# A change to a kernel

A Trainium2 kernel in raw Bass. Each change is traced through the code before it is run; then its result is given, and at the end why.

## The inputs

From the reference program:

~~~python
kernel_name = 'mk_decoder_postln_d1_seqx_r4_6172a6'
~~~

The reference program's inputs, by name, type and shape:

~~~text
x: float32 [1, 2048, 256]
ctx_1024: float32 [1, 1601, 256]
L0_attn_u: float32 [256, 16]
L0_attn_v: float32 [256, 16]
L0_attn_decay_logit: float32 [16]
L0_attn_alpha_logit: float32 [16]
L0_attn_k_base_gate_logit: float32 []
L0_attn_k_base_kernel: float32 [4]
L0_attn_proj_w: float32 [256, 256]
L0_attn_proj_b: float32 [256]
L0_attn_norm1_w: float32 [256]
L0_attn_norm2_w: float32 [256]
L0_attn_mlp_w1: float32 [256, 1024]
L0_attn_mlp_b1: float32 [1024]
L0_attn_mlp_w2: float32 [1024, 256]
L0_attn_mlp_b2: float32 [256]
L0_xattn_Wq: float32 [256, 256]
L0_xattn_Wk: float32 [256, 256]
L0_xattn_Wv: float32 [256, 256]
L0_xattn_gru_wi: float32 [768, 256]
L0_xattn_gru_wh: float32 [768, 256]
L0_xattn_gru_bi: float32 [768]
L0_xattn_gru_bh: float32 [768]
L0_xattn_slot_norm_w: float32 [256]
L0_xattn_input_norm_w: float32 [256]
L0_ffn_router_w: float32 [256, 8]
L0_ffn_router_b: float32 [8]
L0_ffn_expert_bias: float32 [8]
L0_ffn_w1: float32 [8, 256, 1024]
L0_ffn_b1: float32 [8, 1024]
L0_ffn_w2: float32 [8, 1024, 256]
L0_ffn_b2: float32 [8, 256]
~~~

## The kernel

This version passes the check below. Parts that the changes do not touch are left out, as marked.

~~~python
from contextlib import ExitStack
import concourse.bass as bass
from concourse import mybir
F32 = mybir.dt.float32
F32R = mybir.dt.float32r
I32 = mybir.dt.int32
ALU = mybir.AluOpType
ACT = mybir.ActivationFunctionType
AX_X = mybir.AxisListType.X
P = 128
T = 2048
D = 256
DH = D // P
NT = T // P
CH = 512
NC = T // CH
TPC = CH // P
# ... lines 18 to 21 left out
F = 4 * D
FT = F // P
M = 1601
MT = -(-M // P)
MROWS = [min(P, M - m * P) for m in range(MT)]
ITERS = 3
NE = 8
# ... lines 29 to 33 left out
def bc(ap, axis, n):
    return ap.unsqueeze(axis).broadcast_to([*ap.shape[:axis], n, *ap.shape[axis:]])
# ... lines 36 to 46 left out
def rsqrt_steps(v, chain, y, x, tmp):
    chain.step(v.tensor_scalar(tmp.bitcast(I32), x.bitcast(I32), 1, None, ALU.logical_shift_right))
    chain.step(v.tensor_scalar(y.bitcast(I32), tmp.bitcast(I32), -1.0, RSQRT_MAGIC, ALU.mult, ALU.add))
    for _ in range(NEWTON):
# ... lines 51 to 57 left out
def decay_attention_and_mlp(nc, io, shared):
    ident, ones, sT = shared["ident"], shared["ones"], shared["sT"]
    with ExitStack() as ctx:
        def sb(name, shape, dt=F32):
            return ctx.enter_context(nc.sbuf_tensor(name, shape, dt))
        def sem(name):
            return ctx.enter_context(nc.semaphore(name))
        bank = [ctx.enter_context(nc.psum_tensor(f"a_bank{i}", [P, CH], F32)) for i in range(8)]
# ... lines 66 to 70 left out
        hT_hi = sb("a_hT_hi", [P, DH, 3 * CH], F32R)
        hT_lo = sb("a_hT_lo", [P, DH, 3 * CH], F32R)
        g32 = sb("a_g32", [P, 2, CH])
        g_hi = sb("a_g_hi", [P, FT, CH], F32R)
        g_lo = sb("a_g_lo", [P, FT, CH], F32R)
        w1_32 = sb("a_w1_32", [P, DH * F])
        w2_32 = n2[:].rearrange("p a t d -> p (a t d)")
        w1_hi = sb("a_w1_hi", [P, DH, F], F32R)
        w1_lo = sb("a_w1_lo", [P, DH, F], F32R)
        w2_hi = sb("a_w2_hi", [P, FT, D], F32R)
        w2_lo = sb("a_w2_lo", [P, FT, D], F32R)
# ... lines 82 to 84 left out
        cols = sb("a_cols", [P, 2 * DH + FT])
# ... lines 86 to 89 left out
        expo = sb("a_expo", [P, 2, NSUB + 1], I32)
# ... lines 91 to 126 left out
        def chunk(c):
            return slice(c * CH, (c + 1) * CH)
        PROJ_BANKS = (0, 1, 6, 7)
        block = ctx.enter_context(nc.Block())
        @block.sync
        def _(sp):
            sp.dma_start(x[:], io["x"].rearrange("(t p) d -> p t d", p=P)).then_inc(ld_x, 16)
            sp.wait_ge(ld_xT, 16)
            sp.dma_start(w1_32[:].rearrange("p (c f) -> p c f", c=DH),
                         io["mlp_w1"].rearrange("(c p) f -> p c f", p=P)).then_inc(ld_mlp, 16)
            sp.dma_start(w2_32.rearrange("p (c f) -> p c f", c=FT),
                         io["mlp_w2"].rearrange("(c p) f -> p c f", p=P)).then_inc(ld_mlp, 16)
            for c in range(NC):
                ts = slice(c * TPC, (c + 1) * TPC)
                sp.wait_ge(x1_ok, c + 1)
                sp.dma_start(io["x1"].rearrange("(t p) d -> p t d", p=P)[:, ts], h2[:, ts]).then_inc(x1_out, 16)
            sp.wait_ge(x1_out, 16 * NC)
        @block.gpsimd
        def _(pool):
# ... lines 146 to 192 left out
        @block.scalar
        def _(act):
            act.wait_ge(zeroed, 1)
            act.dma_start(sg[:, 0:R], io["decay"].partition_broadcast(P)).then_inc(ld_t, 16)
            act.dma_start(sg[:, R:2 * R], io["alpha"].partition_broadcast(P)).then_inc(ld_t, 16)
            act.dma_start(sg[64:64 + R, 2 * R:2 * R + 1], io["decay"].unsqueeze(1)).then_inc(ld_t, 16)
            act.dma_start(sg[:, 2 * R + 1:], io["gate"].partition_broadcast(P)).then_inc(ld_t, 16)
            act.dma_start(traw[:], io["taps"].partition_broadcast(P)).then_inc(ld_t, 16)
# ... lines 201 to 204 left out
            for i, name in enumerate(("norm1_w", "proj_b", "mlp_b2")):
                act.dma_start(rows[:, i], io[name].partition_broadcast(P)).then_inc(ld_w, 16)
# ... lines 207 to 238 left out
            def high_part(c):
                for h in range(DH):
                    act.wait_ge(hT_mm, DH * c + h + 1)
                    act.activation(hT_hi[:, h, chunk(c % 3)], bank[2 + (c % 2) * 2 + h][:], ACT.Copy,
                                   scale=cols[:, 2 + h:3 + h]).then_inc(hT_hi_ok, 1)
            def take_x1(c):
                for h in range(DH):
                    act.wait_ge(x1_mm, DH * c + h + 1)
                    act.activation(sT[:, h, chunk(c)], bank[2 + (c % 2) * 2 + h][:], ACT.Copy).then_inc(x1_sb, 1)
# ... lines 248 to 251 left out
            for c in range(NC):
                for f in range(FT):
                    n = c * FT + f
# ... lines 255 to 265 left out
        def low_part(v, c):
            for h in range(DH):
                v.wait_ge(hT_hi_ok, DH * c + h + 1)
                v.scalar_tensor_tensor(out=hT_lo[:, h, chunk(c % 3)], in0=bank[2 + (c % 2) * 2 + h][:],
                                       scalar=cols[:, 2 + h:3 + h], in1=hT_hi[:, h, chunk(c % 3)].bitcast(F32),
                                       op0=ALU.mult, op1=ALU.subtract).then_inc(hT_lo_ok, 1)
        @block.vector
        def _(v):
# ... lines 274 to 367 left out
            for c in range(NC):
                for f in range(FT):
                    n = c * FT + f
# ... lines 371 to 390 left out
        @block.tensor
        def _(pe):
# ... lines 393 to 472 left out
            for c in range(NC):
                pe.wait_ge(hT_lo_ok, DH * (c + 1))
                for f in range(FT):
                    n = c * FT + f
# ... lines 477 to 479 left out
                    for h in range(DH):
                        last = three_pass(pe, bank[6 + f % 2][:], w1_hi[:, h, fs], w1_lo[:, h, fs],
                                          hT_hi[:, h, chunk(c % 3)], hT_lo[:, h, chunk(c % 3)], h == 0, h == DH - 1)
# ... lines 483 to 489 left out
                for j in range(TPC):
# ... lines 491 to 493 left out
                    for f in range(FT):
                        pe.wait_ge(g_ok, c * FT + f + 1)
                        last = three_pass(pe, bank[t % 2][:, 0:D], g_hi[:, f, j * P:(j + 1) * P], g_lo[:, f, j * P:(j + 1) * P],
                                          w2_hi[:, f], w2_lo[:, f], f == 0, f == FT - 1)
# ... lines 498 to 500 left out
def cross_attention(nc, io, shared):
    ident, ones, sT = shared["ident"], shared["ones"], shared["sT"]
    HALF = T // 2
    G = 3 * D
    V_STEPS, v_steps = NC * (1 + RSQRT_STEPS) + MT * (NC + 2) + 2 + NC * DH * 2, []
    with ExitStack() as ctx:
        def sb(name, shape, dt=F32, stack=ctx):
            return stack.enter_context(nc.sbuf_tensor(name, shape, dt))
        def sem(name, stack=ctx):
# ... lines 510 to 519 stand in the diff
        wh_lo = sb("x_wh_lo", [P, DH, G], F32R)
        rs16 = sb("x_rs16", [P, MT])
        bias = sb("x_bias", [P, 4 * DH])
        def hs(h):
            return slice(h * P, (h + 1) * P)
        def chunk(c):
            return slice(c * CH, (c + 1) * CH)
        sn_hi = sb("x_sn_hi", [P, DH, T], F32R)
        sn_lo = sb("x_sn_lo", [P, DH, T], F32R)
        diag = sb("x_diag", [P, 2, CH])
# ... lines 530 to 536 left out
        class SlotNorm:
# ... lines 538 to 541 left out
            def squares(self, act, g, c):
                if self.reused(c):
                    act.wait_ge(stat_mm, g - 1)
                act.activation(self.sq[c % 2], sT[:, :, chunk(c)], ACT.Square).then_inc(sq_ok, 1)
# ... lines 546 to 570 left out
            def normed(self, v, g, c):
# ... lines 572 to 575 left out
                v.tensor_tensor(self.u32[c % 2], sT[:, :, chunk(c)], bc(bank[6 + c % 2], 1, DH), ALU.mult).then_inc(prod_ok, 1)
            def normed_hi(self, act, g, c):
                act.wait_ge(prod_ok, g + 1)
                act.activation(sn_hi[:, :, chunk(c)], self.u32[c % 2], ACT.Copy).then_inc(sn_hi_ok, 1)
            def normed_lo(self, v, g, c):
                v.wait_ge(sn_hi_ok, g + 1)
                v.tensor_tensor(sn_lo[:, :, chunk(c)], self.u32[c % 2], sn_hi[:, :, chunk(c)].bitcast(F32),
                                ALU.subtract).then_inc(sn_lo_ok, 1)
        with ExitStack() as pre:
            first_sq = sb("y_sq", [P, 2, DH, CH], stack=pre)
            first_u32 = sb("y_u32", [P, 2, DH, CH], stack=pre)
            first = SlotNorm([first_sq[:, i] for i in range(2)], [first_u32[:, i] for i in range(2)], first=True)
# ... lines 588 to 594 stand in the diff
        acc = sb("x_acc", [P, T])
# ... lines 596 to 602 stand in the diff
        U = [e[:, c].rearrange("p (h n) -> p h n", h=DH) for c in range(2)] + [room[:, DH * c:DH * (c + 1)] for c in range(2)]
        u_hi = [p_hi[:, i].rearrange("p (h n) -> p h n", h=DH) for i in range(2)]
        u_lo = [p_lo[:, i].rearrange("p (h n) -> p h n", h=DH) for i in range(2)]
        norm = SlotNorm(sq, u32)
        (score_mm, neg_ok, exp_ok, inv_ok, p_hi_ok, p_lo_ok, acc_ok, upd_mm) = (
            sem(n) for n in ("score_mm", "neg_ok", "exp_ok", "inv_ok", "p_hi_ok", "p_lo_ok", "acc_ok", "upd_mm"))
        (U_ok, s_hi_ok, s_lo_ok, row_mm, rdiag_ok, rbc_mm, u_ok, u_hi_ok, u_lo_ok) = (
# ... lines 610 to 613 left out
        Q = 2 * MT
        def turn(q):
            if q < MT - 1:
                return 0, q
            return {MT - 1: (1, 0), MT: (0, MT - 1)}.get(q, (1, q - MT))
        block = ctx.enter_context(nc.Block())
        @block.scalar
        def _(act):
            with act.Fori(0, ITERS) as it:
# ... lines 623 to 629 stand in the diff
                def slots_hi(c):
                    act.activation(sn_hi[:, :, chunk(c)], sT[:, :, chunk(c)], ACT.Copy).then_inc(s_hi_ok, 1)
                def take_updates(c):
                    b = 4 + DH * c if c < 2 else DH * (c - 2)
                    act.activation(U[c], psum[:, b:b + DH], ACT.Copy).then_inc(U_ok, 1)
                def updates_hi(c):
# ... lines 636 to 642 left out
                for m in range(MT):
                    n = MROWS[m]
                    if m == MT - 1:
                        weights_hi(MT - 1)
                    act.wait_ge(neg_ok, it * MT + m + 1)
                    if m == 0:
                        act.wait_ge(sn_lo_ok, it * NC + NC)
                    for half in range(2):
# ... lines 651 to 657 stand in the diff
                    act.wait_ge(inv_ok, it * MT + m + 1)
                    weights_hi(m if m < MT - 1 else MT)
                for m in range(1, MT):
                    weights_hi(MT + m)
                    if m == 2:
                        act.wait_ge(upd_mm, it * Q + MT + 1)
                        act.wait_ge(acc_ok, (it + 1) * MT * NC)
                        act.wait_ge(p_lo_ok, it * Q + MT + 1)
# ... lines 666 to 669 left out
                act.wait_ge(upd_mm, (it + 1) * Q)
                act.wait_ge(p_lo_ok, (it + 1) * Q)
# ... lines 672 to 691 left out
                        act.activation(z, bank[2], ACT.Sigmoid, bias=bias[:, DH + h:DH + h + 1]).then_inc(z_ok, 1)
                        act.wait_ge(arg_ok, it * GH + i + 1)
                        act.activation(new, arg, ACT.Tanh, bias=bias[:, 2 * DH + h:2 * DH + h + 1]).then_inc(n_ok, 1)
        @block.vector
        def _(v):
            with v.Fori(0, ITERS) as it:
# ... lines 698 to 704 stand in the diff
                        v.wait_ge(acc_ok, it * MT * NC + (m - 1) * NC + c + 1)
                        v.scalar_tensor_tensor(out=acc[0:n, chunk(c)], in0=src, scalar=inv[0:n, m, 2:3],
                                               in1=acc[0:n, chunk(c)], op0=ALU.mult, op1=ALU.add).then_inc(acc_ok, 1)
# ... lines 708 to 714 stand in the diff
                    v.scalar_tensor_tensor(out=p_lo[0:n, q % 2], in0=src, scalar=inv[0:n, m, 2:3],
                                           in1=p_hi[0:n, q % 2].bitcast(F32), op0=ALU.mult,
                                           op1=ALU.subtract).then_inc(p_lo_ok, 1)
                norm.rms(v, k, it * NC + NC - 1, NC - 1)
                for m in range(MT):
                    n = MROWS[m]
# ... lines 721 to 736 left out
                    v.wait_ge(exp_ok, it * Q + 2 * m + 2)
# ... lines 738 to 746 left out
                def slots_lo(c):
                    v.wait_ge(s_hi_ok, it * NC + c + 1)
                    v.tensor_tensor(sn_lo[:, :, chunk(c)], sT[:, :, chunk(c)], sn_hi[:, :, chunk(c)].bitcast(F32),
# ... lines 750 to 775 left out
                for c in range(NC):
# ... lines 777 to 779 left out
                    for h in range(DH):
                        i = c * DH + h
                        r, z, arg, new = (gates[i % 2][:, j] for j in range(4))
                        s = sT[:, h, chunk(c)]
# ... lines 784 to 791 left out
                        v.wait_ge(hr_ok, it * GH + i + 1)
                        v.wait_ge(in_mm, it * GH + i + 1)
                        v.tensor_tensor(arg, arg, bank[3], ALU.add).then_inc(arg_ok, 1)
                        v.wait_ge(n_ok, it * GH + i + 1)
                        k.step(v.tensor_tensor(s, s, new, ALU.subtract))
                        k.step(v.tensor_tensor(s, s, z, ALU.mult))
                        v.tensor_tensor(s, s, new, ALU.add).then_inc(s_ok, 1)
# ... lines 799 to 804 stand in the diff
                norm.add_squares(pool, it * NC + NC - 1, NC - 1)
                for c in range(NC - 1):
                    norm.add_squares(pool, (it + 1) * NC + c, c)
        @block.tensor
        def _(pe):
            with pe.Fori(0, ITERS) as it:
                def update(q):
                    half, m = turn(q)
                    n = MROWS[m]
                    pe.wait_ge(p_lo_ok, it * Q + q + 1)
                    for c in range(2):
                        for h in range(DH):
                            b = (4 if half == 0 else 0) + DH * c + h
                            last = three_pass(pe, bank[b], v_hi[0:n, m, hs(h)], v_lo[0:n, m, hs(h)],
                                              p_hi[0:n, q % 2, chunk(c)], p_lo[0:n, q % 2, chunk(c)], m == 0, m == MT - 1)
                    last.then_inc(upd_mm, 1)
                for m in range(MT):
                    n = MROWS[m]
                    ks = slice(m * P, m * P + n)
                    for c in range(NC):
# ... lines 825 to 830 left out
                        elif c % 2 == 0:
                            pe.wait_ge(exp_ok, it * Q + 2 * (m - 1) + c // 2 + 1)
                        for h in range(DH):
                            last = three_pass(pe, bank[c][0:n], kq_hi[:, h, ks], kq_lo[:, h, ks],
                                              sn_hi[:, h, chunk(c)], sn_lo[:, h, chunk(c)], h == 0, h == DH - 1)
# ... lines 836 to 838 left out
                pe.wait_ge(exp_ok, (it + 1) * Q)
# ... lines 840 to 844 left out
                for m in range(1, MT):
                    update(MT + m)
                    if m == 5:
                        pe.wait_ge(acc_ok, (it + 1) * MT * NC)
# ... lines 849 to 854 left out
                def gate(b, e_from, h, c, parts, counted):
                    cols = slice(e_from * D + h * P, e_from * D + (h + 1) * P)
                    slots = [(wh_hi, wh_lo, sn_hi[:, k, chunk(c)], sn_lo[:, k, chunk(c)], k) for k in range(DH)]
# ... lines 858 to 865 left out
                for c in range(NC):
                    after = (it + 1) * NC + c - 1
                    pe.wait_ge(s_lo_ok, it * NC + c + 1)
                    for h in range(DH):
# ... lines 870 to 874 left out
                        gate(0, 2, h, c, "s", hn_mm)
                        if i > 0:
                            pe.wait_ge(r_ok, it * GH + i)
                        gate(1, 0, h, c, "su", r_mm)
# ... lines 879 to 882 left out
                        gate(2, 1, h, c, "su", z_mm)
# ... lines 884 to 887 left out
                        gate(3, 2, h, c, "u", in_mm)
# ... lines 889 to 891 left out
def prepare_context(nc, io, ctx, bank, dest):
# ... lines 893 to 895 left out
    def sb(name, shape, dt=F32):
        return ctx.enter_context(nc.sbuf_tensor("y_" + name, shape, dt))
    def sem(name):
        return ctx.enter_context(nc.semaphore("y_" + name))
    cx = sb("cx", [P, MT, D])
    cxT = sb("cxT", [P, DH, M])
# ... lines 902 to 919 left out
    keys = [(h, c) for c in range(-(-M // CH)) for h in range(DH)]
    gru = [(h, n0, min(CH, G - n0)) for h in range(DH) for n0 in range(0, G, CH)]
    with nc.Block() as block:
        @block.sync
        def _(sp):
            for t, name in ((wq, "Wq"), (wk, "Wk"), (wv, "Wv")):
                sp.dma_start(t[:], io[name].rearrange("(c p) f -> p c f", p=P)).then_inc(ld_w, 16)
            sp.dma_start(cols[:], io["x_cols"]).then_inc(ld_w, 16)
            sp.dma_start(cxT[:], io["ctxT"].rearrange("(c p) t -> p c t", p=P)).then_inc(ld_cT, 16)
            sp.wait_ge(zeroed, 1)
            sp.dma_start(cx[:, 0:FULL], io["ctx"][0:FULL * P].rearrange("(t p) d -> p t d", p=P)).then_inc(ld_c, 16)
            sp.dma_start(cx[0:MROWS[-1], FULL], io["ctx"][FULL * P:]).then_inc(ld_c, 16)
            sp.dma_start(wiT[:], io["gru_wiT"].rearrange("(c p) f -> p c f", p=P)).then_inc(ld_g, 16)
            sp.dma_start(whT[:], io["gru_whT"].rearrange("(c p) f -> p c f", p=P)).then_inc(ld_g, 16)
            sp.dma_start(bi[:], io["gru_cols"]).then_inc(ld_g, 16)
        @block.gpsimd
        def _(pool):
            for c in range(FIRST):
                norm.add_squares(pool, c, c)
            pool.wait_ge(wh_hi_ok, 1)
            pool.tensor_tensor(wh_lo[:], whT[:], wh_hi[:].bitcast(F32), ALU.subtract).then_inc(wh_lo_ok, 1)
            pool.wait_ge(v_hi_ok, 2)
            pool.tensor_tensor(v_lo[:, VG[1]], v32[:, VG[1]], v_hi[:, VG[1]].bitcast(F32), ALU.subtract).then_inc(wh_lo_ok, 1)
            pool.wait_ge(wh_lo_ok, 2)
        @block.scalar
        def _(act):
            norm.squares(act, 0, 0)
            norm.squares(act, 1, 1)
            norm.normed_hi(act, 0, 0)
            norm.squares(act, 2, 2)
            def keys_hi(i):
                h, c = keys[i]
                n = min(CH, M - c * CH)
                act.wait_ge(kq_mm, i + 1)
                act.activation(kq_hi[:, h, c * CH:c * CH + n], bank[KEY_BANKS[i % DEEP]][:, 0:n], ACT.Copy,
                               scale=cols[:, DH + h:DH + h + 1]).then_inc(kq_hi_ok, 1)
            keys_hi(0)
            norm.normed_hi(act, 1, 1)
            keys_hi(1)
            act.wait_ge(ld_c, 32)
            for m in range(MT):
                if m >= 2:
                    act.wait_ge(squares, m - 1)
                act.activation(junk[:, m % 2], cx[:, m], ACT.Square, accum_out=ss[:, m:m + 1]).then_inc(squares, 1)
            keys_hi(2)
            norm.normed_hi(act, 2, 2)
            keys_hi(3)
            for i in range(4, len(keys)):
                keys_hi(i)
            act.wait_ge(ld_g, 48)
            act.activation(wh_hi[:], whT[:], ACT.Copy).then_inc(wh_hi_ok, 1)
            act.wait_ge(v32_ok, MT)
            for g in range(2):
                act.activation(v_hi[:, VG[g]], v32[:, VG[g]], ACT.Copy).then_inc(v_hi_ok, 1)
            for i, (h, n0, n) in enumerate(gru):
                act.wait_ge(wi_mm, i + 1)
                act.activation(wi_hi[:, h, n0:n0 + n], bank[4 + i][:, 0:n], ACT.Copy,
                               scale=cols[:, h:h + 1]).then_inc(wi_hi_ok, 1)
        @block.vector
        def _(v):
# ... lines 980 to 989 left out
            def keys_lo(i):
                h, c = keys[i]
                n = min(CH, M - c * CH)
                v.wait_ge(kq_hi_ok, i + 1)
                v.scalar_tensor_tensor(out=kq_lo[:, h, c * CH:c * CH + n], in0=bank[KEY_BANKS[i % DEEP]][:, 0:n],
                                       scalar=cols[:, DH + h:DH + h + 1],
                                       in1=kq_hi[:, h, c * CH:c * CH + n].bitcast(F32),
# ... lines 997 to 1027 left out
        @block.tensor
        def _(pe):
            norm.square_sums(pe, 0, 0)
            norm.square_sums(pe, 1, 1)
            pe.wait_ge(ld_w, 64)
            for h in range(DH):
                for k in range(DH):
                    last = pe.matmul(bank[h][:, 0:D], wk[:, k, h * P:(h + 1) * P], wq[:, k], start=(k == 0), stop=(k == DH - 1))
                last.then_inc(wkq_mm, 1)
            norm.broadcast(pe, 0, 0)
            norm.square_sums(pe, 2, 2)
            pe.wait_ge(wkq_ok, DH)
            pe.wait_ge(ld_cT, 16)
            for i, (h, c) in enumerate(keys):
                if i == 1 or i == 3:
                    norm.broadcast(pe, (i + 1) // 2, (i + 1) // 2)
                n = min(CH, M - c * CH)
                if i >= DEEP:
                    pe.wait_ge(kq_lo_ok, i - DEEP + 1)
                for k in range(DH):
                    last = pe.matmul(bank[KEY_BANKS[i % DEEP]][:, 0:n], wkq[:, k, h * P:(h + 1) * P], cxT[:, k, c * CH:c * CH + n],
                                     start=(k == 0), stop=(k == DH - 1))
                last.then_inc(kq_mm, 1)
            pe.wait_ge(ld_g, 48)
            pe.wait_ge(prod_ok, FIRST)
            for i, (h, n0, n) in enumerate(gru):
                for k in range(DH):
                    last = pe.matmul(bank[4 + i][:, 0:n], wv[:, k, h * P:(h + 1) * P], wiT[:, k, n0:n0 + n],
                                     start=(k == 0), stop=(k == DH - 1))
                last.then_inc(wi_mm, 1)
SLOTS = 256
SH = SLOTS // P
TOP = 2
TILES = T * TOP // SLOTS + NE - 1
ROWS = TILES * SLOTS
PLACES = ROWS // P
assert PLACES <= P
# ... lines 1065 to 1070 left out
    for t in tiles:
        mark = k.mark(v.bn_aggr(mv[:, t], stats[:, t]))
    v.wait_ge(k.sem, mark)
    k.step(v.tensor_scalar(nb[:, sl], mv[:, sl, 1], EPS_LN, None, ALU.add))
    rsqrt_steps(v, k, rs[:, sl], nb[:, sl], tmp[:, sl])
    v.scalar_tensor_tensor(out=nb[:, sl], in0=mv[:, sl, 0], scalar=-1.0, in1=rs[:, sl], op0=ALU.mult,
                           op1=ALU.mult).then_inc(counted, 1)
# ... lines 1078 to 1083 stand in the diff
    with ExitStack() as ctx:
        def sb(name, shape, dt=F32):
            return ctx.enter_context(nc.sbuf_tensor("r_" + name, shape, dt))
        def sem(name):
            return ctx.enter_context(nc.semaphore("r_" + name))
        bank = [ctx.enter_context(nc.psum_tensor(f"r_bank{i}", [P, CH], F32)) for i in range(8)]
        TURN_BANKS = (0, 1, 6, 7)
# ... lines 1091 to 1097 left out
        earlier_i = sb("earlier_i", [P, NE], I32)
        tile_no = sb("tile_no", [P, TILES], I32)
        lane_i = sb("lane_i", [P, P], I32)
        row_i = sb("row_i", [P, TOP, NT], I32)
        spare_i = sb("spare_i", [P, PLACES], I32)
        earlier, tile_f, lane, row, spare = (sb(n, t.shape) for n, t in (
# ... lines 1104 to 1109 left out
        chosen = [sb(f"chosen{k}", [P, NT, NE]) for k in range(TOP)]
# ... lines 1111 to 1114 left out
        cnt = sb("cnt", [P, NE], I32)
# ... lines 1116 to 1118 left out
        pf = sb("pf", [P, TOP, NT])
        pi, hi_i, lo_i = (sb(n, [P, KT], I32) for n in ("pi", "hi_i", "lo_i"))
        hi_f, lo_f = sb("hi_f", [P, KT]), sb("lo_f", [P, KT])
        lane_is = sb("lane_is", [P, 4, KT // 4, P], F32R)
        in_column = sb("in_column", [P, KT, PLACES])
        column_is = sb("column_is", [P, KT, PLACES], F32R)
        found, empty = sb("found", [P, PLACES]), sb("empty", [P, PLACES])
        found_i = sb("found_i", [P, PLACES], I32)
        loaded = shared["loaded"]
# ... lines 1128 to 1132 left out
        block = ctx.enter_context(nc.Block())
        @block.sync
        def _(sp):
            x1 = io["x1"].rearrange("(t p) d -> p t d", p=P)
            for c in range(NC):
                ts = slice(c * TPC, (c + 1) * TPC)
                sp.dma_start(x2[:, ts], x1[:, ts]).then_inc(loaded[c], 16)
# ... lines 1140 to 1146 stand in the diff
        @block.gpsimd
        def _(pool):
            g = Chain(pool, gchain)
            g.step(pool.memset(tri[:], 1.0))
            g.step(pool.affine_select(out=tri[:], in_=tri[:], compare_op=ALU.is_ge, fill=0.0,
                                      base=-1, pattern=[[1, P]], channel_multiplier=-1))
            pool.iota(tile_no[:], pattern=[[1, TILES]], base=0, channel_multiplier=0).then_inc(consts, 1)
            pool.iota(earlier_i[:], pattern=[[-1, NE]], base=NE, channel_multiplier=0).then_inc(consts, 1)
            pool.iota(lane_i[:], pattern=[[1, P]], base=0, channel_multiplier=0).then_inc(consts, 1)
            pool.iota(row_i[:], pattern=[[T, TOP], [P, NT]], base=1, channel_multiplier=1).then_inc(consts, 1)
            pool.iota(spare_i[:], pattern=[[P, PLACES]], base=TOP * T + 1, channel_multiplier=1).then_inc(consts, 1)
            pool.memset(cum[:], 0.0).then_inc(consts, 1)
            pool.memset(end[:], 0.0).then_inc(consts, 1)
            pool.wait_ge(consts, 7)
            for to, i in ((tile_f, tile_no), (earlier, earlier_i), (lane, lane_i), (row, row_i), (spare, spare_i)):
                pool.tensor_copy(to[:], i[:]).then_inc(consts, 1)
            pool.wait_ge(consts, 12)
            row_kt = row[:].rearrange("p k t -> p (k t)")
            for q in range(4):
                ks = quarter(q)
                pool.wait_ge(in_column_ok, q + 1)
                pool.tensor_tensor(column_is[:, ks], in_column[:, ks], bc(row_kt[:, ks], 2, PLACES), ALU.mult).then_inc(column_ok, 1)
        @block.scalar
        def _(act):
            def apply(c):
                act.wait_ge(norm_ok, c + 1)
                for t in range(c * TPC, (c + 1) * TPC):
                    act.activation(x2[:, t], x2[:, t], ACT.Identity, bias=nb[:, t:t + 1], scale=rs[:, t:t + 1]).then_inc(x2_ok, 1)
            def take_turned(c):
                for t in range(c * TPC, (c + 1) * TPC):
                    act.wait_ge(x2T_mm, t + 1)
                    if t >= 4:
                        act.wait_ge(lg_mm, t - 3)
                    act.activation(x2T[:, t % 4].rearrange("p h n -> p (h n)"), bank[2 + t % 2][:, 0:D], ACT.Copy).then_inc(x2T_ok, 1)
            for c in range(NC):
                apply(c)
                take_turned(c)
            act.wait_ge(sub_ok, 1)
            act.activation(pr[:], lg[:], ACT.Exp).then_inc(exp_ok, 1)
        @block.vector
        def _(v):
# ... lines 1188 to 1207 left out
            for i in range(TOP):
                options = pr if i == 0 else left
                k.step(v.tensor_reduce(gate[:, i], options[:], AX_X, ALU.max))
                k.step(v.tensor_tensor(equal[:], options[:], bc(gate[:, i], 2, NE), ALU.is_equal))
# ... lines 1212 to 1217 left out
            k.step(v.tensor_tensor(red[:], gate[:, 0], gate[:, 1], ALU.add))
            k.step(v.tensor_scalar(red[:], red[:], 1e-9, None, ALU.add))
            k.step(v.reciprocal(red[:], red[:]))
            for i in range(TOP):
                k.step(v.tensor_tensor(gate[:, i], gate[:, i], red[:], ALU.mult))
# ... lines 1223 to 1243 left out
            for i in range(TOP):
# ... lines 1245 to 1251 left out
            for g in range(4):
                ks = quarter(g)
                v.tensor_tensor(in_column[:, ks], bc(lane[:, 0:PLACES], 1, KT // 4), bc(hi_f[:, ks], 2, PLACES), ALU.is_equal).then_inc(in_column_ok, 1)
# ... lines 1255 to 1259 left out
            k.step(v.tensor_scalar(found[:], bank[7][:, 0:PLACES], -1.0, None, ALU.add))
            k.step(v.tensor_scalar(empty[:], bank[7][:, 0:PLACES], 0.0, None, ALU.is_equal))
# ... lines 1262 to 1264 left out
            k.step(v.tensor_tensor(row_of[:], found[:], empty[:], ALU.add))
        @block.tensor
        def _(pe):
# ... lines 1268 to 1303 left out
            for i in range(KT):
                pe.wait_ge(lane_ok, i // (KT // 4) + 1)
                pe.wait_ge(column_ok, i // (KT // 4) + 1)
                last = pe.matmul(bank[7][:, 0:PLACES], lane_is[:, i // (KT // 4), i % (KT // 4)], column_is[:, i],
                                 start=(i == 0), stop=(i == KT - 1))
            last.then_inc(found_mm, 1)
def experts(nc, io, shared):
    ident, sT, emap = shared["ident"], shared["sT"], shared["emap"]
    token_of, row_of = shared["token_of"], shared["row_of"]
    w1, w2, b1, b2, ld_e = (shared[n] for n in ("w1", "w2", "b1", "b2", "ld_e"))
    FP = FT // 2
    with ExitStack() as ctx:
        def sb(name, shape, dt=F32):
            return ctx.enter_context(nc.sbuf_tensor("e_" + name, shape, dt))
        def sem(name):
            return ctx.enter_context(nc.semaphore("e_" + name))
        bank = [ctx.enter_context(nc.psum_tensor(f"e_bank{i}", [P, CH], F32)) for i in range(8)]
        w1_hi, w1_lo = sb("w1_hi", [P, DH, F], F32R), sb("w1_lo", [P, DH, F], F32R)
        w2_hi, w2_lo = sb("w2_hi", [P, FT, D], F32R), sb("w2_lo", [P, FT, D], F32R)
        xT_hi, xT_lo = sb("xT_hi", [P, 2, DH, SLOTS], F32R), sb("xT_lo", [P, 2, DH, SLOTS], F32R)
        g_hi, g_lo = sb("g_hi", [P, FT, SLOTS], F32R), sb("g_lo", [P, FT, SLOTS], F32R)
        room = sT[:].rearrange("p c (a n) -> p (c a) n", n=CH)
        xg = [room[:, i].rearrange("p (s d) -> p s d", s=SH) for i in range(2)]
        y = [room[:, 2 + i].rearrange("p (s d) -> p s d", s=SH) for i in range(2)]
        g32 = [room[:, 4 + i].rearrange("p (f n) -> p f n", f=2) for i in range(2)]
        tokens, rows = sb("tokens", [P, 2 * SH], I32), sb("rows", [P, 2 * SH], I32)
# ... lines 1330 to 1336 left out
        block = ctx.enter_context(nc.Block())
        @block.sync
        def _(sp):
            sp.wait_ge(w1_hi_ok, TILES * FP)
            sp.wait_ge(w1_lo_ok, TILES * FP)
            sp.dma_start(shared["rows_back"], io["x2"].rearrange("(t p) d -> p t d", p=P)).then_inc(shared["ld_back"], 16)
        @block.gpsimd
        def _(pool):
# ... lines 1345 to 1353 left out
            def give(i, slot):
                pool.wait_ge(y_ok, SH * i + 1)
                pool.tensor_copy(rows[:, slot * SH:(slot + 1) * SH], row_of[:, bass.ds(i * SH, SH)]).then_inc(rows_ok, 1)
# ... lines 1357 to 1362 left out
            def weights(i, first=False):
# ... lines 1364 to 1366 left out
                for f in range(FP - 1):
                    pool.tensor_copy(w2_hi[:, 2 * f:2 * f + 2], w2[:, bass.ds(ex, 1), 2 * f:2 * f + 2].rearrange("p e c f -> p (e c) f")).then_inc(w2_hi_ok, 1)
            take(0, 0, first=True)
            take(1, 1, first=True)
            pool.wait_ge(ld_e, 16 * (2 * NE + 2))
            weights(0, first=True)
            take(2, 0)
            weights(1)
            take(3, 1)
            give(0, 0)
            with pool.Fori(1, TILES // 2 - 1) as it:
                for slot in range(2):
                    i = it * 2 + slot
                    weights(i)
                    take(i + 2, slot)
                    give(i - 1, 1 - slot)
            weights(TILES - 3)
            take(TILES - 1, 0)
            give(TILES - 4, 1)
            for i in range(TILES - 2, TILES):
                weights(i)
# ... lines 1388 to 1391 left out
        @block.scalar
        def _(act):
            act.wait_ge(ld_e, 16 * (2 * NE + 2))
# ... lines 1395 to 1397 left out
            def w1_high(i, ex, f):
                cols = slice(f * 2 * P, (f + 1) * 2 * P)
                act.activation(w1_hi[:, :, cols], w1[:, bass.ds(ex, 1), :, cols].rearrange("p e c f -> p (e c) f"), ACT.Copy).then_inc(w1_hi_ok, 1)
            def body(i, slot, n, first=False, last=False):
# ... lines 1402 to 1406 left out
                act.activation(w2_hi[:, FT - 2:], w2[:, bass.ds(ex, 1), FT - 2:].rearrange("p e c f -> p (e c) f"), ACT.Copy).then_inc(w2_hi_last, 1)
                for f in range(FP):
# ... lines 1409 to 1411 left out
                    for a in range(2):
                        act.activation(g32[f % 2][:, a], bank[1 + f % 2][:, a * SLOTS:(a + 1) * SLOTS], ACT.Gelu,
                                       bias=b1[:, bass.ds(ex * FT + (2 * f + a), 1)]).then_inc(g32_ok, 1)
# ... lines 1415 to 1433 left out
        @block.vector
        def _(v):
            v.wait_ge(ld_e, 16 * (2 * NE + 2))
# ... lines 1437 to 1440 left out
            def split_w1(i, ex, f):
                cols = slice(f * 2 * P, (f + 1) * 2 * P)
                v.wait_ge(w1_hi_ok, i * FP + f + 1)
                v.tensor_tensor(w1_lo[:, :, cols], w1[:, bass.ds(ex, 1), :, cols].rearrange("p e c f -> p (e c) f"),
                                w1_hi[:, :, cols].bitcast(F32), ALU.subtract).then_inc(w1_lo_ok, 1)
            def split_w2(i, ex, f):
# ... lines 1447 to 1450 left out
                v.tensor_tensor(w2_lo[:, 2 * f:2 * f + 2], w2[:, bass.ds(ex, 1), 2 * f:2 * f + 2].rearrange("p e c f -> p (e c) f"),
                                w2_hi[:, 2 * f:2 * f + 2].bitcast(F32), ALU.subtract).then_inc(w2_lo_ok, 1)
            def body(i, slot, n, warm_up=False, last=False):
# ... lines 1454 to 1463 left out
                for s in range(SH):
# ... lines 1465 to 1470 left out
                    v.tensor_tensor(y[slot][:, s], bank[3 + s][:, 0:D], b2[:, bass.ds(ex * D, D)], ALU.add).then_inc(y_ok, 1)
# ... lines 1472 to 1481 left out
        @block.tensor
        def _(pe):
# ... lines 1484 to 1489 left out
            def body(i, slot, n, first=False, last=False):
# ... lines 1491 to 1503 left out
                for s in range(SH):
                    if not first:
                        pe.wait_ge(y_ok, (i - 1) * SH + s + 1)
                    for f in range(FT):
# ... lines 1508 to 1511 left out
                        mm = three_pass(pe, bank[3 + s][:, 0:D], g_hi[:, f, ss], g_lo[:, f, ss], w2_hi[:, f], w2_lo[:, f],
                                        f == 0, f == FT - 1)
# ... lines 1514 to 1521 left out
def combine(nc, io, shared):
    gate, x2, yk, ld_back = shared["gate"], shared["rows_back"], shared["results_back"], shared["ld_back"]
    with ExitStack() as ctx:
        def sb(name, shape, dt=F32):
            return ctx.enter_context(nc.sbuf_tensor("c_" + name, shape, dt))
        def sem(name):
            return ctx.enter_context(nc.semaphore("c_" + name))
# ... lines 1529 to 1531 left out
        loaded, BEFORE = shared["loaded"], 16
        block = ctx.enter_context(nc.Block())
        def chunk(c):
            return slice(c * TPC, (c + 1) * TPC)
        @block.sync
        def _(sp):
            for c in range(NC):
                for k in range(TOP):
                    results = io["results"][k * T:(k + 1) * T].rearrange("(t p) d -> p t d", p=P)
                    sp.dma_start(yk[:, k, chunk(c)], results[:, chunk(c)]).then_inc(loaded[c], 16)
            out = io["out"].rearrange("(t p) d -> p t d", p=P)
            for c in range(NC):
                sp.wait_ge(out_ok, (c + 1) * TPC)
                sp.dma_start(out[:, chunk(c)], x2[:, chunk(c)]).then_inc(stored, 16)
            sp.wait_ge(stored, 16 * NC)
        @block.scalar
        def _(act):
            def weigh(c):
                act.wait_ge(loaded[c], BEFORE + 16 * TOP)
                for t in range(c * TPC, (c + 1) * TPC):
                    act.activation(yk[:, 0, t], yk[:, 0, t], ACT.Copy, scale=gate[:, 0, t:t + 1]).then_inc(gated, 1)
            weigh(0)
            for c in range(NC):
                if c + 1 < NC:
                    weigh(c + 1)
                act.wait_ge(norm_ok, c + 1)
                for t in range(c * TPC, (c + 1) * TPC):
                    act.activation(x2[:, t], x2[:, t], ACT.Identity, bias=nb[:, t:t + 1], scale=rs[:, t:t + 1]).then_inc(out_ok, 1)
        @block.gpsimd
        def _(pool):
            pool.wait_ge(ld_back, 16)
            for c in range(NC):
                for t in range(c * TPC, (c + 1) * TPC):
                    pool.wait_ge(gated, t + 1)
                    pool.tensor_tensor(x2[:, t], x2[:, t], yk[:, 0, t], ALU.add).then_inc(summed, 1)
        @block.vector
        def _(v):
            k = Chain(v, vchain)
            for c in range(NC):
                tiles = list(range(c * TPC, (c + 1) * TPC))
                v.wait_ge(loaded[c], BEFORE + 16 * TOP)
                for t in tiles:
                    v.wait_ge(summed, t + 1)
                    mark = k.mark(v.scalar_tensor_tensor(out=x2[:, t], in0=yk[:, 1, t], scalar=gate[:, 1, t:t + 1],
                                                         in1=x2[:, t], op0=ALU.mult, op1=ALU.add))
                v.wait_ge(vchain, mark)
                layer_norm_factors(v, k, tiles, x2, stats, mv, rs, tmp, nb, norm_ok)
def program(nc, io):
    with ExitStack() as ctx:
        def sb(name, shape, dt=F32):
            return ctx.enter_context(nc.sbuf_tensor(name, shape, dt))
# ... lines 1583 to 1612 stand in the diff
    from concourse.bass_utils import run_bass_kernel_spmd
    a = {name: np.asarray(value) for name, value in inputs.items()}
    def turned(x):
        return np.ascontiguousarray(x.T)
    def columns(*names):
        return np.ascontiguousarray(np.concatenate([a[n].reshape(-1, P).T for n in names], axis=1))
    x, context = a["x"][0], a["ctx_1024"][0]
    send = {
        "x": x, "xT": turned(x), "u": a["L0_attn_u"], "v": a["L0_attn_v"],
        "decay": a["L0_attn_decay_logit"], "alpha": a["L0_attn_alpha_logit"],
        "gate": a["L0_attn_k_base_gate_logit"].reshape(1), "taps": a["L0_attn_k_base_kernel"],
# ... lines 1624 to 1626 left out
        "ctx": context, "ctxT": turned(context),
# ... lines 1628 to 1632 left out
        "w1": a["L0_ffn_w1"], "w2": a["L0_ffn_w2"], "b1_cols": columns("L0_ffn_b1"), "b2": a["L0_ffn_b2"],
    }
    nc = bacc.Bacc("TRN2", target_bir_lowering=False, num_devices=1, dynamic_dma_scratch_size=4096)
    io = {k: nc.dram_tensor(f"in_{k}", v.shape, F32, kind="ExternalInput").ap() for k, v in send.items()}
    for name, shape in (("x1", (T, D)), ("x2", (T, D)), ("results", (TOP * T + ROWS, D))):
        io[name] = nc.dram_tensor(f"scratch_{name}", shape, F32).ap()
    io["out"] = nc.dram_tensor("out", (T, D), F32, kind="ExternalOutput").ap()
# ... lines 1640 to 1642 left out
~~~

## The check

Each version is built for the chip and then run in the instruction-level simulator with its race detector on. The run must end, and the outputs must be finite and agree with the reference within bounds. A version can fail by a data race, a semaphore race, a deadlock, NaN or inf, wrong values, a read of memory that it has not written, or a refusal by the build. The simulator fills memory that was never written with NaN and refuses most reads of bytes that still belong to an earlier tile.

## Change 1, to the kernel above

~~~diff
--- before.py
+++ after.py
@@ -510,10 +510,14 @@
             return stack.enter_context(nc.semaphore("x_" + name))
         psum = ctx.enter_context(nc.psum_tensor("x_psum", [P, 8, CH], F32))
         bank = [psum[:, i] for i in range(8)]
+        w1 = nc.alloc_sbuf_tensor_at("x_w1", [P, NE, DH, F], F32, offset=-(-nc.sbuf_base // 32) * 32)
         kq_hi = sb("x_kq_hi", [P, DH, M], F32R)
         kq_lo = sb("x_kq_lo", [P, DH, M], F32R)
         v_hi = sb("x_v_hi", [P, MT, D], F32R)
         v_lo = sb("x_v_lo", [P, MT, D], F32R)
+        E_beside = NE * DH * F // HALF - -(-2 * (DH * M + MT * D) // HALF)
+        E_first = sb("x_E_first", [P, E_beside, HALF])
+        sb("x_gap", [P, NE * DH * F - 2 * (DH * M + MT * D) - E_beside * HALF])
         wi_hi = sb("x_wi_hi", [P, DH, G], F32R)
         wi_lo = sb("x_wi_lo", [P, DH, G], F32R)
         wh_hi = sb("x_wh_hi", [P, DH, G], F32R)
@@ -588,7 +592,8 @@
             dest = dict(kq_hi=kq_hi, kq_lo=kq_lo, v_hi=v_hi, v_lo=v_lo, wi_hi=wi_hi, wi_lo=wi_lo, wh_hi=wh_hi,
                         wh_lo=wh_lo, rs16=rs16, bias=bias, norm=first, st=st, s_ok=s_ok, prod_ok=prod_ok, vchain=vchain)
             prepare_context(nc, io, pre, bank, dest)
-        E = sb("x_E", [P, MT, HALF])
+        E_rest = sb("x_E_rest", [P, MT - E_beside, HALF])
+        E = [E_first[:, m] for m in range(E_beside)] + [E_rest[:, m] for m in range(MT - E_beside)]
         e = sb("x_e", [P, 2, HALF])
         p_hi = sb("x_p_hi", [P, 2, HALF], F32R)
         p_lo = sb("x_p_lo", [P, 2, HALF], F32R)
@@ -596,7 +601,7 @@
         rw = sb("x_rw", [P, NT])
         mx = sb("x_mx", [P, 2, NC + 2])
         inv = sb("x_inv", [P, MT, 3])
-        room = E[:].rearrange("p m (a n) -> p (m a) n", n=CH)
+        room = E_rest[:].rearrange("p m (a n) -> p (m a) n", n=CH)
         gates = [room[:, 4 + 4 * i:8 + 4 * i] for i in range(2)]
         sq = [room[:, 12 + DH * i:12 + DH * (i + 1)] for i in range(2)]
         u32 = [room[:, 16 + DH * i:16 + DH * (i + 1)] for i in range(2)]
@@ -623,7 +628,7 @@
                 def weights_hi(q):
                     half, m = turn(q)
                     n = MROWS[m]
-                    src = e[0:n, m % 2] if half == 0 else E[0:n, m]
+                    src = e[0:n, m % 2] if half == 0 else E[m][0:n]
                     if q >= 2:
                         act.wait_ge(upd_mm, it * Q + q - 1)
                     act.activation(p_hi[0:n, q % 2], src, ACT.Copy, scale=inv[0:n, m, 2:3]).then_inc(p_hi_ok, 1)
@@ -651,7 +656,7 @@
                         if half == 0 and m >= 2:
                             act.wait_ge(acc_ok, it * MT * NC + (m - 2) * NC + 2)
                             act.wait_ge(p_lo_ok, it * Q + m - 1)
-                        out = e[0:n, m % 2] if half == 0 else E[0:n, m]
+                        out = e[0:n, m % 2] if half == 0 else E[m][0:n]
                         act.activation(out, psum[0:n, 2 * half:2 * half + 2].rearrange("p a n -> p (a n)"), ACT.Exp,
                                        bias=inv[0:n, m, 0:1], scale=rs16[0:n, m:m + 1],
                                        accum_out=mx[0:n, m % 2, NC + half:NC + half + 1]).then_inc(exp_ok, 1)
@@ -698,7 +703,7 @@
                 k = Chain(v, vchain, it * V_STEPS + dest["steps"])
                 def add_weights(m, c):
                     n = MROWS[m]
-                    src = e[0:n, m % 2, chunk(c)] if c < 2 else E[0:n, m, chunk(c - 2)]
+                    src = e[0:n, m % 2, chunk(c)] if c < 2 else E[m][0:n, chunk(c - 2)]
                     if m == 0:
                         v.tensor_scalar(acc[0:n, chunk(c)], src, inv[0:n, m, 2:3], None, ALU.mult).then_inc(acc_ok, 1)
                     else:
@@ -708,7 +713,7 @@
                 def weights_lo(q):
                     half, m = turn(q)
                     n = MROWS[m]
-                    src = e[0:n, m % 2] if half == 0 else E[0:n, m]
+                    src = e[0:n, m % 2] if half == 0 else E[m][0:n]
                     v.wait_ge(p_hi_ok, it * Q + q + 1)
                     if q >= 2:
                         v.wait_ge(upd_mm, it * Q + q - 1)
@@ -799,6 +804,13 @@
                         if c >= 1 and h == 0:
                             norm.normed(v, after, c - 1)
                 v_steps.append(k.n)
+        @block.sync
+        def _(sp):
+            sp.wait_ge(upd_mm, ITERS * Q)
+            sp.wait_ge(p_lo_ok, ITERS * Q)
+            sp.wait_ge(acc_ok, ITERS * MT * NC)
+            for e in range(NE):
+                sp.dma_start(w1[:, e], io["w1"][e].rearrange("(c p) f -> p c f", p=P)).then_inc(shared["ld_e"], 16)
         @block.gpsimd
         def _(pool):
             with pool.Fori(0, ITERS) as it:
@@ -1078,6 +1090,7 @@
 def route(nc, io, shared):
     ident, ones, sT = shared["ident"], shared["ones"], shared["sT"]
     emap, token_of, row_of, gate = shared["emap"], shared["token_of"], shared["row_of"], shared["gate"]
+    w2, b1, b2, ld_e = (shared[n] for n in ("w2", "b1", "b2", "ld_e"))
     KT = TOP * NT
     def quarter(g):
         return slice(g * KT // 4, (g + 1) * KT // 4)
@@ -1140,7 +1153,10 @@
             sp.dma_start(rw[:], io["router_w"].rearrange("(c p) e -> p c e", p=P)).then_inc(ld_r, 16)
             sp.dma_start(rb[:, 0], io["router_b"].partition_broadcast(P)).then_inc(ld_r, 16)
             sp.dma_start(rb[:, 1], io["expert_bias"].partition_broadcast(P)).then_inc(ld_r, 16)
-            shared["load_weights"](sp)
+            sp.dma_start(b1[:], io["b1_cols"]).then_inc(ld_e, 16)
+            sp.dma_start(b2[:], io["b2"].rearrange("e d -> (e d)").partition_broadcast(P)).then_inc(ld_e, 16)
+            for e in range(NE):
+                sp.dma_start(w2[:, e], io["w2"][e].rearrange("(c p) f -> p c f", p=P)).then_inc(ld_e, 16)
             sp.wait_ge(x2_ok, NT)
             sp.dma_start(io["x2"].rearrange("(t p) d -> p t d", p=P), x2[:]).then_inc(kept, 16)
             sp.wait_ge(kept, 16)
@@ -1583,30 +1599,19 @@
         shared = {"ident": sb("ident", [P, P]), "ones": sb("ones", [P, P]), "sT": sb("sT", [P, DH, T])}
         shared["loaded"] = [ctx.enter_context(nc.semaphore(f"loaded{c}")) for c in range(NC)]
         decay_attention_and_mlp(nc, io, shared)
+        shared |= {"ld_e": ctx.enter_context(nc.semaphore("ld_e"))}
         cross_attention(nc, io, shared)
+        w1 = sb("w1", [P, NE, DH, F])
+        w2, b1, b2 = sb("w2", [P, NE, FT, D]), sb("b1", [P, NE * FT]), sb("b2", [P, NE * D])
+        place_of_w1 = w1[:].rearrange("p e c f -> p (e c f)")
         shared |= {"emap": sb("emap", [P, TILES], I32), "token_of": sb("token_of", [P, PLACES], I32),
-                   "row_of": sb("row_of", [P, PLACES], I32), "gate": sb("gate", [P, TOP, NT])}
-        with ExitStack() as weights:
-            def wsb(name, shape):
-                return weights.enter_context(nc.sbuf_tensor(name, shape, F32))
-            w1, w2 = wsb("w1", [P, NE, DH, F]), wsb("w2", [P, NE, FT, D])
-            b1, b2 = wsb("b1", [P, NE * FT]), wsb("b2", [P, NE * D])
-            ld_e = weights.enter_context(nc.semaphore("ld_e"))
-            place_of_w1 = w1[:].rearrange("p e c f -> p (e c f)")
-            shared |= {"w1": w1, "w2": w2, "b1": b1, "b2": b2, "ld_e": ld_e,
-                       "rows_back": place_of_w1[:, 0:NT * D].rearrange("p (t d) -> p t d", t=NT),
-                       "results_back": place_of_w1[:, NT * D:3 * NT * D].rearrange("p (k t d) -> p k t d", k=TOP, t=NT),
-                       "ld_back": weights.enter_context(nc.semaphore("ld_back"))}
-            def load_weights(sp):
-                sp.dma_start(b1[:], io["b1_cols"]).then_inc(ld_e, 16)
-                sp.dma_start(b2[:], io["b2"].rearrange("e d -> (e d)").partition_broadcast(P)).then_inc(ld_e, 16)
-                for e in range(NE):
-                    sp.dma_start(w1[:, e], io["w1"][e].rearrange("(c p) f -> p c f", p=P)).then_inc(ld_e, 16)
-                    sp.dma_start(w2[:, e], io["w2"][e].rearrange("(c p) f -> p c f", p=P)).then_inc(ld_e, 16)
-            shared["load_weights"] = load_weights
-            route(nc, io, shared)
-            experts(nc, io, shared)
-            combine(nc, io, shared)
+                   "row_of": sb("row_of", [P, PLACES], I32), "gate": sb("gate", [P, TOP, NT]), "w1": w1, "w2": w2, "b1": b1, "b2": b2,
+                   "rows_back": place_of_w1[:, 0:NT * D].rearrange("p (t d) -> p t d", t=NT),
+                   "results_back": place_of_w1[:, NT * D:3 * NT * D].rearrange("p (k t d) -> p k t d", k=TOP, t=NT),
+                   "ld_back": ctx.enter_context(nc.semaphore("ld_back"))}
+        route(nc, io, shared)
+        experts(nc, io, shared)
+        combine(nc, io, shared)
 def kernel(**inputs):
     import numpy as np
     import concourse.bacc as bacc
~~~

### Trace

1. Hunks, in order.
   - `cross_attention` gains `w1` ("x_w1") at a fixed offset, `E_first` and `x_gap`.
   - `E` becomes a list over `E_first` and `E_rest`, and `room` now views `E_rest`.
   - Four index sites change from `E[0:n, m]` to `E[m][0:n]`.
   - A new sync stream waits on `upd_mm`, `p_lo_ok` and `acc_ok`, then loads eight slices of `io["w1"]` on `ld_e`.
   - `route` loads b1, b2 and w2 itself.
   - `program` creates `ld_e` before `cross_attention`. It allocates w1, w2, b1 and b2 directly after it, ahead of `emap` and the rest.

2. Constants: DH=2, M=1601, MT=13, HALF=1024, NE=8, F=1024. w1 has 8*2*1024 = 16384 words per partition, 65536 bytes. The keys and values hold 2*(3202+3328) = 13060 words. `E_beside` = 16 - ceil(13060/1024) = 16 - 13 = 3. `E_first` takes 3072 words, and the gap is 16384 - 13060 - 3072 = 252, which is positive and a legal shape.

3. Can w1 spill into `wi_hi`? Unpadded, the six tensors end at exactly 65536 bytes. If each is padded to 32 bytes, kq_hi and kq_lo become 12832 each and the gap 1024, so the end is 65600. In both cases `wi_hi` starts at or beyond the end of w1, so the fixed placement touches only kq, v, `E_first` and the gap.

4. Does the later `w1 = sb("w1", ...)` fall on the same bytes? Below `cross_attention` stand ident (512 bytes), ones (512) and sT (16384), all multiples of 32. The printed lines show only PSUM taken before x_w1 (line 511), and `program` makes only the `ld_e` semaphore in between. After `cross_attention` returns, its stack is released and w1 is the first SBUF allocation. The base is the same, provided the placed allocation does not itself move the base; its internals are not printed. Moving `emap` and the others behind w1 is what keeps the two addresses equal.

5. Is x_w1 written while old data is still read?
   - kq is read by score matmuls, and v by `update`. The PE issues all scores of an iteration before its last update, and that update's `last.then_inc(upd_mm, 1)` comes at the end. The Trainium skill's TensorE page says matmuls start and complete in program order. Q=26, so `upd_mm` reaches 26, 52, 78, and `sp.wait_ge(upd_mm, ITERS * Q)` asks for 78, reached only by the last update.
   - `E_first` is read by `weights_hi` (ACT). `weights_lo` waits `p_hi_ok` for the same q before incrementing `p_lo_ok`, so 78 of `p_lo_ok` covers both readers.
   - The third reader is `add_weights`, which increments `acc_ok` once per (m, c). The total is 3*13*4 = 156, exactly what is awaited.
   - Exp writes into `E_first` come before `exp_ok`, on which those reads depend. No early write remains.

6. Does `room` still fit and stay safe? `E_rest` has 10 blocks, so 20 rows of 512. U takes rows 0 to 3, gates 4 to 11, sq 12 to 15 and u32 16 to 19. The last index is 19, so it fits. The aliases move from E[0..9] to E[3..12].
   - After the E reads: `take_updates(2)` and `take_updates(3)` write rows 0 to 3 (E[3], E[4]) under waits on all of `upd_mm` and `p_lo_ok`. All of `acc_ok` is awaited earlier at `m == 2`. These are total counts, so which E index lies underneath does not matter.
   - Before the E writes: at m=0 ACT waits `sn_lo_ok` at it*4+4. That count needs the last `normed_lo`, which needs `prod_ok` and so the square sums of updated slots, hence `s_ok` and the gate reads. The wait precedes E[0], and so E[3] and E[12] as well. Trips 0, 1 and 2 behave alike.

7. First iteration: chunk 3 uses `norm` with sq in `room`, while chunks 0 to 2 used `first` in the `pre` space. `E_rest` and its followers are placed over released `pre` space after the `with nc.Block()` in `prepare_context`, as `E` was. That placement is not a new kind of reuse.

8. Index shapes: `E_first[:, m]` is [128, 1024], `[0:n]` gives [n, 1024], and `[0:n, chunk(c - 2)]` gives [n, 512]. For m=12, n=65. All match the old operands. The DMA target `w1[:, e]` is [128, 2, 1024], and the source rearranged to "p c f" is the same. Inside the sync function, `e` is a local loop variable and does not disturb the tensor `e` held by the other closures.

9. Semaphore `ld_e`: 8 w1 loads, 8 w2, b1 and b2 give 18*16 = 288. `experts` waits 16*(2*NE+2) = 288 on ACT, Pool and DVE. Only the full total satisfies these, so no partial mix can meet one. `ld_e` lives in the program's stack, so the w1 loads may remain in flight across the block end; route's tensors lie behind w1. The w2, b1 and b2 writes start in `route`, after the attention block, as before. `shared` gains "w2", "b1" and "b2" before `route` reads them, and "w1" before `experts`.

10. Space. Attention holds roughly 17+64+24+32+4+40+8+8+8+8 = 213 KiB plus small tensors, about 1 KiB over before. Preparation now also carries `E_first` and the gap, about 13 KiB more. Its known tensors in bytes:
   - shared 17408, w1 region 65600, wi and wh 24576, rs16 and bias 96, sn 32768, diag 4096, first 16384: 160928.
   - cx 13312 and cxT 12832 bring 187072.
   - The six weight arrays, at their apparent sizes of 6144 and 12288, bring 205504.
   - v32, wkq and junk are declared in left-out lines; if separate (13312, 2048, 2048), the sum is 222912.
   The SBUF page gives 224 KiB active. Less the requested 4096 of DMA scratch that is 225280, and a little less is usable, so about 2,200 bytes would remain for the small tensors. Lines 902 to 919 are left out, so the total cannot be formed, and no overflow is shown.

11. Forecast: the riskiest new access is the x_w1 load over kq, v and `E_first`. It is closed by the three `sp.wait_ge` lines with totals 78, 78 and 156, and its readers by `ld_e` at 288. What remains open is the preparation space and the placement call. The version is expected to pass.

Verdict before the run: it passes the check (chance of passing: 82 in 100).

### Result

The version read memory that it had not written, or went out of bounds.

~~~text
RuntimeError: Attempt to read data for sbuf tensor w1 (id: 95) accessed memory that's potentially conflicting with
  - x_w1_2629 (line 513, 
~~~

## Trying a fix

The message, cut after "line 513, ", refuses a read of the tensor `w1` (id 95) because its bytes conflict with `x_w1`. The new sync stream fills the region through the handle placed in `cross_attention`. Later `program` makes a second tensor with `w1 = sb("w1", [P, NE, DH, F])` on those bytes and puts it in `shared`. `route` no longer writes w1, so `experts` makes the first access through the second handle: a read of data that still belongs to `x_w1`. Equal addresses, which step 4 argues for, do not hand over ownership. The repair must pass the written handle on while still reserving its space. `rows_back` and `results_back` have the same slip, because `place_of_w1` views the second tensor. Rebinding `w1` in `program` mends all of them at once.

~~~diff
--- before.py
+++ after.py
@@ -512,4 +512,5 @@
         bank = [psum[:, i] for i in range(8)]
         w1 = nc.alloc_sbuf_tensor_at("x_w1", [P, NE, DH, F], F32, offset=-(-nc.sbuf_base // 32) * 32)
+        shared["w1"] = w1
         kq_hi = sb("x_kq_hi", [P, DH, M], F32R)
         kq_lo = sb("x_kq_lo", [P, DH, M], F32R)
@@ -1602,5 +1603,6 @@
         shared |= {"ld_e": ctx.enter_context(nc.semaphore("ld_e"))}
         cross_attention(nc, io, shared)
-        w1 = sb("w1", [P, NE, DH, F])
+        sb("w1_place", [P, NE, DH, F])
+        w1 = shared["w1"]
         w2, b1, b2 = sb("w2", [P, NE, FT, D]), sb("b1", [P, NE * FT]), sb("b2", [P, NE * D])
         place_of_w1 = w1[:].rearrange("p e c f -> p (e c f)")
~~~

The loads, the reads in `experts` and the reuse in `combine` now all go through `x_w1`. `w1_place` reserves the same 65536 bytes per partition and is never accessed, like `x_gap`, so later tensors keep their addresses and the space total is unchanged. The `ld_e` total stays 288. The remaining risks are that the placed handle does not outlive `cross_attention`, that the unused reservation counts as a conflict, or that a fault in `experts` or `combine` was hidden. All three look small. Chance of passing: 87 in 100.

The patched version passed the check.

The run confirms that one handle for loads and reads passes; the patched version was not run on a chip. The patch makes the reads go through the tensor that the loads wrote; it adds no wait, and the early loads stay. At equal bases the same bytes are accessed as before, so the patch only quiets the check and changes nothing that a chip would do. The first try's "have the same slip" is false: `rows_back` and `results_back` were each written through the second tensor before `combine` read them. `"w1": w1` in `shared` is now redundant.

## Why change 1 failed

The deciding rule is the checker's: bytes that still belong to one tensor may, in most reads, not be read as another. It comes from the message and the stated check. In the kernel before the change one `wsb("w1", ...)` was both loaded and read.

A chip addresses bytes, not names. If both tensors start at the same base, as the code intends, a chip would read the loaded weights, so only the checker objects. Exact equality of the addresses is not printed.

The trace in hindsight. Step 4 stopped short. It asked "Does the later `w1 = sb("w1", ...)` fall on the same bytes?" and did not ask whose bytes they are, though the check refuses most reads of bytes that still belong to an earlier tile. Searching for a writer of the program's `w1` before the weight splits in `experts` would have shown none in the printed lines.

Step 9 leaves the same gap: `"w1"` being in `shared` before `experts` is true, but it says that a handle exists, not that it was written. The 288 on `ld_e` orders the loads but does not settle ownership.

Step 11 named the load over the keys and values as riskiest; the fault was at the reader's end, which the same step wrongly called closed "by `ld_e` at 288".

One count in step 10 is off: "six weight arrays" should be five (`wq`, `wk`, `wv`, `wiT`, `whT`), though 6144 plus 12288 and the totals are right.

To carry over. When a change prefetches into a tensor placed at a fixed offset and a later stage allocates its own tensor over that place, check that the later reads go through the handle that the load wrote, as well as that the addresses agree.
